# A change to a kernel

A Trainium2 kernel in Tile. Each change is traced through the code before it is run; then its result is given, and at the end why.

## The inputs

From the reference program:

~~~python
kernel_name = 'mk_seq_postln_d2_jaxref_r8_69c835'
~~~

The reference program's inputs, by name, type and shape:

~~~text
L0_attn_x: float32 [8, 256, 256]
L0_attn_W_Q: float32 [16, 128, 256]
L0_attn_W_K: float32 [16, 128, 256]
L0_attn_W_V: float32 [16, 128, 256]
L0_attn_W_O: float32 [16, 256, 128]
L0_ffn_gate_w: float32 [256, 32]
L0_ffn_wg: float32 [32, 256, 96]
L0_ffn_wu: float32 [32, 256, 96]
L0_ffn_wd: float32 [32, 96, 256]
L0_ffn_sg: float32 [256, 192]
L0_ffn_su: float32 [256, 192]
L0_ffn_sd: float32 [192, 256]
L1_attn_in_proj_w: float32 [1160, 256]
L1_attn_conv_w: float32 [640, 4]
L1_attn_conv_b: float32 [640]
L1_attn_dt_bias: float32 [8]
L1_attn_A_log: float32 [8]
L1_attn_D: float32 [8]
L1_attn_norm_w: float32 [512]
L1_attn_out_proj_w: float32 [256, 512]
L1_ffn_gate_w: float32 [16, 256]
L1_ffn_expert_up_w: float32 [16, 352, 256]
L1_ffn_expert_down_w: float32 [16, 256, 176]
L1_ffn_shared_up_w: float32 [704, 256]
L1_ffn_shared_down_w: float32 [256, 352]
~~~

## The kernel

This version passes the check below. Parts that the changes do not touch are left out, as marked.

~~~python
# ... lines 1 to 5 stand in the diff
from concourse import mybir
from concourse.masks import make_identity
from concourse._compat import with_exitstack
F32 = mybir.dt.float32
I32 = mybir.dt.int32
AF = mybir.ActivationFunctionType
ALU = mybir.AluOpType
AX = mybir.AxisListType
PSUM = bass.MemoryType.PSUM
P = 128
DM = 256
KC = DM // P
NB, SEQ = 8, 256
GT = 4
GN = GT * P
NG = NB * SEQ // GN
LN_EPS = 1e-5
NH = 16
QH = 4
NTOK = NB * SEQ
# ... lines 26 to 29 left out
class Moe:
    def __init__(self, name, n, f, top, halves):
        self.name, self.n, self.f, self.top = name, n, f, top
        self.halves, self.fh = halves, f // halves
        self.all = n + 2
        self.tiles = (NTOK * top - n) // P + n
        self.rows = n * NTOK + (self.tiles - NTOK * top // P) * P
        self.sure = -(-((NG - 1) * GN * top - n * (P - 1)) // P)
        self.per, self.dper = KC * 2 * f, halves * DM
NOWHERE = 1 << 20
ROW = DM + 2
M0 = Moe("m0", E0, F0, TOP0, 1)
M1 = Moe("m1", E1, F1, TOP1, 2)
ED = 512
HS, PD, ND = 8, 64, 64
PROJ = 2 * ED + 2 * ND + HS
RMS_EPS = 1e-6
CONV0, NORM0, DRES0, DTB0, ALOG0, NPAR = 0, 30, 34, 38, 46, 54
@with_exitstack
def kernel_body(
    ctx: ExitStack,
    tc: tile.TileContext,
    x_in: bass.AP,
    w_heads: bass.AP,
    w_v: bass.AP,
    gate0: bass.AP,
    w_gu0: bass.AP,
    w_dn0: bass.AP,
    w_in: bass.AP,
    w_out: bass.AP,
    params: bass.AP,
    gate1: bass.AP,
    w_gu1: bass.AP,
    w_dn1: bass.AP,
    out: bass.AP,
):
    nc = tc.nc
    const = ctx.enter_context(tc.tile_pool(name="const", bufs=1))
    xpool = ctx.enter_context(tc.tile_pool(name="x", bufs=1))
    small = ctx.enter_context(tc.tile_pool(name="small", bufs=3))
    psum = ctx.enter_context(tc.tile_pool(name="psum", bufs=2, space=PSUM))
    dram = ctx.enter_context(
        tc.tile_pool(name="dram", bufs=1, space=bass.MemoryType.DRAM)
    )
    BANKS = {"a": 3, "b": 2, "c": 2, "d": 1}
    def bank(tag, name):
        return psum.tile([P, 512], F32, name=name, tag=tag, bufs=BANKS[tag])
    x_rows = x_in.rearrange("b s d -> (b s) d")
    out_rows = out.rearrange("b s d -> (b s) d")
    def group_view(rows, g):
        return rows[g * GN : (g + 1) * GN, :].rearrange("(t p) d -> p t d", p=P)
    xg = []
    for g in range(NG):
        xt = xpool.tile([P, GT, DM], F32, name=f"x{g}", tag=f"x{g}")
        xg.append(xt)
    nc.sync.dma_start(xg[0], group_view(x_rows, 0))
    ident = const.tile([P, P], F32, name="ident", tag="ident")
    make_identity(nc, ident)
    cmask = const.tile([P, 3 * P], F32, name="cmask", tag="cmask")
    nc.gpsimd.memset(cmask, 0.0)
    tri = const.tile([P, 3 * P], F32, name="tri", tag="tri")
    nc.gpsimd.memset(tri, 1.0)
    for c in (0, 2):
        cols = slice(c * P, (c + 1) * P)
        nc.gpsimd.affine_select(
            out=cmask[:, cols], in_=cmask[:, cols], compare_op=ALU.is_ge,
            fill=-1e9, base=0, pattern=[[-1, P]], channel_multiplier=1,
        )
        nc.gpsimd.affine_select(
            out=tri[:, cols], in_=tri[:, cols], compare_op=ALU.is_ge,
            fill=0.0, base=0, pattern=[[1, P]], channel_multiplier=-1,
        )
    low = const.tile([P, 2 * P], F32, name="low", tag="low")
    nc.gpsimd.memset(low, 1.0)
    nc.gpsimd.affine_select(
        out=low[:, P:], in_=low[:, P:], compare_op=ALU.is_gt,
        fill=0.0, base=0, pattern=[[-1, P]], channel_multiplier=1,
    )
    ones = const.tile([P, P], F32, name="ones", tag="ones")
    nc.gpsimd.memset(ones, 1.0)
    root = const.tile([P, GT], F32, name="root", tag="root")
# ... lines 111 to 122 left out
    for m in (M0, M1):
        d = disp[m.name] = {}
        new = lambda shape, name, dt=F32: const.tile(
            shape, dt, name=f"{m.name}{name}", tag=f"{m.name}{name}"
# ... lines 127 to 148 left out
    def blank_buckets(m, blank):
        flat = disp[m.name]["xs"].rearrange("r d -> (r d)")
        many = blank.shape[1]
        total, step = m.rows * ROW, P * 60 * ROW
        for at in range(0, total, step):
# ... lines 154 to 165 left out
    w_gate1 = load_gate(gate1, E1, "w_gate1")
    def transposed_x(g, xtpool):
        xT = xtpool.tile([P, KC, GN], F32, name=f"xT{g}", tag="xT")
        for k in range(KC):
            ps = bank("a", f"xTp{g}_{k}")
            for t in range(GT):
                nc.tensor.transpose(
                    ps[:, t * P : (t + 1) * P], xg[g][:, t, k * P : (k + 1) * P], ident
                )
            nc.any.tensor_copy(xT[:, k, :], ps)
        return xT
    def layernorm(g, t):
        x = xg[g][:, t, :]
        st = small.tile([P, 6], F32, name="st", tag="st")
        nc.vector.bn_stats(st, x)
        mv = small.tile([P, 2], F32, name="mv", tag="mv")
        nc.vector.bn_aggr(mv, st)
        rstd = small.tile([P, 1], F32, name="rstd", tag="rstd")
        nc.vector.tensor_scalar_add(rstd, mv[:, 1:2], LN_EPS)
        nc.gpsimd.tensor_tensor(rstd, rstd, root[:, :1], ALU.pow)
        nc.vector.tensor_scalar(x, x, mv[:, 0:1], rstd, ALU.subtract, ALU.mult)
    SYNC, NOSYNC = (
# ... lines 188 to 190 left out
    def unordered(ins, key, done):
# ... lines 192 to 195 left out
        if len(done) > 1:
            tc.add_manual_dep(ins.ins, done[0].ins.name, NOSYNC, reason="behind the first")
        done.append(ins)
    def after_all(ins, first, done):
        if first is None:
            for w in done:
                tc.add_manual_dep(ins.ins, w.ins.name, SYNC, reason="reads what was written")
            return ins
        tc.add_manual_dep(ins.ins, first.ins.name, NOSYNC, reason="behind the first")
        return first
    def route(m, g, wgate, combine):
        d, n, top = disp[m.name], m.n, m.top
        xT = turned.tile([P, KC, GN], F32, name=f"{m.name}xT{g}", tag=f"xT{g}")
# ... lines 209 to 228 left out
        before = small.tile([P, GT, n], F32, name="before", tag="before", bufs=1)
# ... lines 230 to 245 left out
        wide = [P, top, GT, n]
# ... lines 247 to 257 left out
        each = small.tile(wide, F32, name="each", tag="each", bufs=1)
# ... lines 259 to 261 left out
        rows = small.tile([P, top, GT], I32, name=f"{m.name}rows", tag="rows", bufs=2)
# ... lines 263 to 268 left out
        for t in range(GT):
# ... lines 270 to 279 left out
            for k in range(top):
                ins = nc.gpsimd.indirect_dma_start(
# ... lines 282 to 288 left out
    def sure_tiles(m):
        d, n = disp[m.name], m.n
        d["before_last"] = len(d["scatters"])
        wide = [P, n, NTOK // P]
        cnt = bank("a", f"{m.name}cnt0")[:, :n]
        nc.tensor.matmul(cnt, lhsT=ones, rhs=d["run"], start=True, stop=True)
        over = small.tile(wide, F32, name="over", tag="each", bufs=1)
        nc.vector.tensor_tensor(
            over, cnt.unsqueeze(2).broadcast_to(wide),
            steps[:, 1:].unsqueeze(1).broadcast_to(wide), ALU.is_ge,
        )
        nt = small.tile([P, n], F32, name="nt", tag="nt", bufs=1)
        nc.vector.tensor_reduce(nt, over, AX.X, ALU.add)
        yield
        upto = small.tile([P, n], F32, name="upto", tag="upto", bufs=1)
        nc.vector.tensor_tensor_scan(upto, ones[:, :n], nt, 0.0, ALU.mult, ALU.add)
        done = small.tile([P, n], F32, name=f"{m.name}done", tag="done", bufs=1)
        d["done"] = done
        prev = small.tile([P, n], F32, name="prev", tag="prev", bufs=1)
        nc.vector.tensor_sub(prev, upto, nt)
        nc.vector.tensor_scalar_min(prev, prev, float(m.sure))
        nc.vector.tensor_scalar_min(done, upto, float(m.sure))
        nc.vector.tensor_sub(done, done, prev)
        yield from tile_table(m, 0, nt, upto, None)
    def other_tiles(m):
        d, n = disp[m.name], m.n
        wide = [P, n, NTOK // P]
# ... lines 316 to 335 left out
        off = small.tile([P, 1], F32, name="off", tag="off", bufs=1)
        nc.vector.tensor_reduce(off, cur, AX.X, ALU.add)
        yield from tile_table(m, 1, nt, upto, off)
    def tile_table(m, which, nt, upto, off):
# ... lines 340 to 342 left out
        col = small.tile([P, 4], F32, name="col", tag="col", bufs=1)
# ... lines 344 to 356 left out
        ps = bank("a", f"{m.name}tab{which}")
# ... lines 358 to 370 left out
    def load_weights(m, gu, dn, pool, lo, hi, parts, name):
        w = pool.tile([P, (hi - lo) * (m.per + m.dper)], F32, name=name, tag="w")
        at = (hi - lo) * m.per
# ... lines 374 to 383 left out
    class Experts:
        def __init__(self, m, sb):
            self.m, self.sb = m, sb
        def turned(self, x, name):
# ... lines 388 to 392 left out
            xT = self.sb.tile([P, KC, P], F32, name=f"{name}xT", tag="xT")
# ... lines 394 to 429 left out
        def shared(self, g, w, between=None):
# ... lines 431 to 434 left out
            for s in range(len(todo) + 2):
                if s < len(todo):
                    t, i = todo[s]
                    xT = disp[self.m.name]["xT"][g][:, :, t * P : (t + 1) * P]
# ... lines 439 to 442 left out
                if s >= 2 and s % 2 == 1:
                    t = todo[s - 2][0]
                    parts = [(hT.pop(s - 3), slice(0, 1)), (hT.pop(s - 2), slice(1, 2))]
# ... lines 446 to 450 left out
        def routed(self, w):
            m, d = self.m, disp[self.m.name]
            wgu, wdn = w
            rows, experts, xl, xT, h, hT = {}, {}, {}, {}, {}, {}
            first = {}
            why = "the table's entries are bounded by how it is made"
            MANY = 32
            def load(c, i, engine, top):
                which, at, end = (0, i, m.sure) if i < m.sure else (1, i - m.sure, m.tiles - m.sure)
                end = min(end, at + MANY)
                _, got = nc.values_load_multi_w_load_instructions(
# ... lines 462 to 464 left out
                return dict(zip(range(i, i + end - at), got))
            AHEAD = 8
            for s in range(-AHEAD, m.tiles + 2):
                i = s + AHEAD
                if i < m.tiles:
                    if i == m.sure:
                        while extras:
                            extra()
                    if i not in rows:
                        rows.update(load(1, i, mybir.EngineType.SP, m.rows - P))
                    xl[i] = self.sb.tile([P, ROW], F32, name=f"{m.name}xl{i}", tag="xl", bufs=14)
                    ins = nc.sync.dma_start(xl[i], d["xs"][bass.ds(rows[i], P), :])
                    part = i < m.sure
                    sent = d["scatters"][: d["before_last"]] if part else d["scatters"]
                    if part:
                        tc.declare_no_dep(
                            ins.ins, group=f"{m.name}xs", reason="rows of other tokens",
                            keep=[] if part in first else [w.ins for w in sent],
                        )
                    first[part] = after_all(ins, first.get(part), sent)
                i = s + 3
                if 0 <= i < m.tiles:
                    xT[i] = self.turned(xl[i], f"{m.name}{i}")
                i = s + 2
                if 0 <= i < m.tiles:
                    if i not in experts:
                        experts.update(load(0, i, mybir.EngineType.PE, m.n - 1))
                    h[i] = self.hidden(xT.pop(i), wgu, bass.ds(experts[i], 1), f"{m.name}{i}")
                i = s
                if 0 <= i < m.tiles:
                    hT[i] = self.turned_hidden(h.pop(i), f"{m.name}{i}")
                i = s - 2
                if 0 <= i < m.tiles:
                    y = self.down([(hT.pop(i), bass.ds(experts[i], 1))], wdn, f"{m.name}{i}")
                    row = xl.pop(i)
                    ys = self.sb.tile([P, DM], F32, name=f"{m.name}ys{i}", tag="ys", bufs=4)
                    nc.scalar.activation(ys, y, AF.Copy, scale=row[:, DM + 1 :])
                    ins = nc.gpsimd.indirect_dma_start(
                        out=d["ys"],
                        out_offset=bass.IndirectOffsetOnAxis(
                            ap=row[:, DM : DM + 1].bitcast(I32), axis=0
                        ),
                        in_=ys, in_offset=None, bounds_check=NTOK * m.top - 1, oob_is_err=False,
                    )
                    unordered(ins, f"{m.name}ys", d["results"])
                extra()
    def results(m, g, t):
        d, i = disp[m.name], g * GT + t
        gy = rowpool.tile([P, m.top, DM], F32, name=f"{m.name}gy{g}_{t}", tag="r")
        ins = nc.sync.dma_start(
            gy,
            d["ys"][i * P * m.top : (i + 1) * P * m.top, :].rearrange(
                "(p k) d -> p k d", k=m.top
            ),
# ... lines 519 to 529 stand in the diff
        for t in range(GT):
            best = small.tile([P, 8], F32, name="best", tag="best")
            nc.vector.max(best, scores[:, t, :n_exp])
            nc.vector.memset(best[:, top:], -1.0)
            nc.vector.match_replace(rest[:, t, :], best, scores[:, t, :], -2.0)
            if t % 2 == 1:
                yield
        mask = small.tile([P, GT, n_exp], F32, name="mask", tag="mask", bufs=1)
        nc.vector.tensor_single_scalar(mask, rest[:, :, :n_exp], -2.0, ALU.is_equal)
        cw = small.tile([P, GT, n_exp], F32, name="cw", tag="cw", bufs=1)
        nc.vector.tensor_mul(cw, scores[:, :, :n_exp], mask)
        tot = small.tile([P, GT], F32, name="tot", tag="tot")
        nc.vector.tensor_reduce(tot, cw, AX.X, ALU.add)
        nc.vector.tensor_scalar_add(tot, tot, 1e-20)
        nc.vector.reciprocal(tot, tot)
        nc.vector.tensor_mul(cw, cw, tot.unsqueeze(2).broadcast_to([P, GT, n_exp]))
        return cw, mask
    def combine0(lg):
        sc = small.tile([P, GT, E0 + 8 - TOP0], F32, name="sc0", tag="sc", bufs=1)
# ... lines 549 to 551 left out
        nc.scalar.activation(s, s, AF.Exp, scale=-1.0)
        yield
        nc.vector.tensor_scalar_add(s, s, 1.0)
        nc.vector.reciprocal(s, s)
        yield
        return (yield from top_weights(sc, E0, TOP0))
    def combine1(lg):
        wide = [P, GT, E1]
        mx = small.tile([P, GT], F32, name="mx", tag="mx")
        nc.vector.tensor_reduce(mx, lg, AX.X, ALU.max)
        ex = small.tile(wide, F32, name="ex", tag="ex", bufs=1)
        nc.vector.tensor_sub(ex, lg, mx.unsqueeze(2).broadcast_to(wide))
        nc.scalar.activation(ex, ex, AF.Exp)
        yield
        den = small.tile([P, GT], F32, name="den", tag="den")
        nc.vector.tensor_reduce(den, ex, AX.X, ALU.add)
        nc.vector.reciprocal(den, den)
        nc.vector.tensor_mul(ex, ex, den.unsqueeze(2).broadcast_to(wide))
        per = E1 // NGRP1
        gs = small.tile([P, GT, NGRP1 + 8 - TOPG1], F32, name="gs", tag="gs", bufs=1)
        nc.vector.memset(gs[:, :, NGRP1:], -1.0)
        nc.vector.tensor_reduce(
            gs[:, :, :NGRP1], ex.rearrange("p t (g e) -> p t g e", e=per), AX.X, ALU.max
        )
        gm = small.tile([P, GT, NGRP1 + 8 - TOPG1], F32, name="gm", tag="gm", bufs=1)
        for t in range(GT):
# ... lines 578 to 580 left out
            nc.vector.match_replace(gm[:, t, :], best, gs[:, t, :], 2.0)
        yield
        nc.vector.tensor_single_scalar(gm, gm, 1.5, ALU.is_gt)
        sc = small.tile([P, GT, E1 + 8 - TOP1], F32, name="sc1", tag="sc", bufs=1)
# ... lines 585 to 593 left out
    extras = []
    def extra():
        while extras:
            try:
                next(extras[0])
                return
            except StopIteration:
                extras.pop(0)
    SCALE = 1.0 / math.sqrt(P)
    w_head = {}
    turned = ctx.enter_context(tc.tile_pool(name="turned", bufs=1))
    rowpool = ctx.enter_context(tc.tile_pool(name="rows", bufs=4))
    wshared = ctx.enter_context(tc.tile_pool(name="wshared", bufs=1))
    with ExitStack() as st:
        xtpool = st.enter_context(tc.tile_pool(name="xT", bufs=2))
# ... lines 609 to 615 left out
        for q in range(NH // QH):
            at = NH * 6 * P + q * KC * QH * P
# ... lines 618 to 644 left out
        def project_qk(g, h, xT):
            got = []
            for i in range(2):
                ps = bank("a", f"qkp{g}_{h}_{i}")
                for k in range(KC):
                    at = (2 * i + k) * P
# ... lines 651 to 661 left out
        def probabilities(g, h, b, qT, kT):
            c0 = b * SEQ
# ... lines 664 to 674 left out
            total = small.tile([P, 2], F32, name=f"total{g}_{h}_{b}", tag="total")
            pr = pp.tile([P, 3 * P], F32, name=f"pr{g}_{h}_{b}", tag="pr", bufs=5)
            for i, cols in enumerate((slice(0, P), slice(P, 3 * P))):
                nc.vector.tensor_tensor_reduce(
                    out=neg[:, cols], in0=sc[:, cols], in1=cmask[:, cols],
                    scale=-SCALE, scalar=3.0e38, op0=ALU.add, op1=ALU.min,
                    accum_out=least[:, i : i + 1],
                )
                nc.scalar.activation(
                    pr[:, cols], neg[:, cols], AF.Exp, bias=least[:, i : i + 1],
                    scale=-1.0, accum_out=total[:, i : i + 1],
# ... lines 686 to 690 left out
        def attend(g, h, b, pr, vs, zps):
# ... lines 692 to 698 left out
            cols = slice((h % QH) * P, (h % QH + 1) * P)
# ... lines 700 to 720 left out
        for g in range(NG):
            xT = transposed_x(g, xtpool)
            waiting, zs, zps = [], [], None
            def second_half():
                nonlocal zs, zps
                h, b, pr, vs = waiting.pop(0)
# ... lines 727 to 729 left out
                if b == 1:
                    z = zp.tile([P, GN], F32, name=f"z{g}_{h}", tag="z")
                    nc.scalar.copy(z, zps)
                    zs.append(z)
# ... lines 734 to 736 left out
            for h in range(NH):
                if h % QH == 0:
                    vs = project_v(g, h // QH, xT)
                qT, kT = project_qk(g, h, xT)
                for b in range(2):
                    waiting.append((h, b, probabilities(g, h, b, qT, kT), vs))
                    if len(waiting) > LAG:
                        second_half()
                    extra()
            while waiting:
                second_half()
            extras.append(route(M0, g, w_gate0, combine0))
            if g == NG - 2:
                extras.append(sure_tiles(M0))
        extras.append(other_tiles(M0))
    sw = ctx.enter_context(tc.tile_pool(name="ssmw", bufs=1))
    par = sw.tile([P, NPAR], F32, name="par", tag="par")
    win = sw.tile([P, KC, PROJ], F32, name="win", tag="win")
    wout = sw.tile([P, ED // P, DM], F32, name="wout", tag="wout")
    a_neg = sw.tile([P, HS], F32, name="a_neg", tag="a_neg")
    def load_mixer():
        nc.sync.dma_start(par, params)
        nc.sync.dma_start(win, w_in)
        nc.sync.dma_start(wout, w_out)
    def mixer_weights():
        for j in range(ED // P):
            nc.vector.tensor_scalar_mul(
                wout[:, j, :], wout[:, j, :], par[:, NORM0 + j : NORM0 + j + 1]
            )
        nc.scalar.activation(a_neg, par[:, ALOG0 : ALOG0 + HS], AF.Exp)
        nc.vector.tensor_scalar_mul(a_neg, a_neg, -1.0)
    def mixture(m, gu, dn, wsh, early, late):
        with ExitStack() as st:
            sb = st.enter_context(tc.tile_pool(name=f"{m.name}sb", bufs=4))
            wpool = st.enter_context(tc.tile_pool(name=f"{m.name}w", bufs=1))
# ... lines 772 to 774 left out
                ex.shared(g, wsh)
            if m is M0:
                load_mixer()
            ex.routed(w)
            late(ex)
    first = {}
    def after0(ex):
        for g in range(NG - 1, NG):
            ex.shared(g, wsh0)
        mixer_weights()
        for t in range(3):
# ... lines 786 to 818 stand in the diff
                for k in range(KC):
                    nc.tensor.matmul(
                        ps[:, t * HS : (t + 1) * HS], lhsT=xT[:, k, t * P : (t + 1) * P],
# ... lines 822 to 828 stand in the diff
                par[:, DTB0 : DTB0 + HS].unsqueeze(1).broadcast_to(shape),
# ... lines 830 to 836 stand in the diff
            nc.vector.tensor_mul(z, z, u)
            z2 = new("dtz2")
            nc.vector.tensor_mul(z2, z, z)
            s = new("dts")
            nc.vector.tensor_scalar_mul(s, z2, 1.0 / 17.0)
            for k in (15, 13, 11, 9, 7, 5, 3):
                nc.vector.scalar_tensor_tensor(s, s, 1.0 / k, z2, ALU.add, ALU.mult)
            nc.vector.scalar_tensor_tensor(s, s, 1.0, z, ALU.add, ALU.mult)
            dt = new("dt")
            nc.vector.tensor_scalar_max(dt, v, 0.0)
            nc.vector.scalar_tensor_tensor(dt, s, 2.0, dt, ALU.mult, ALU.add)
# ... lines 848 to 1017 stand in the diff
        ahead = [results(M1, *at) for at in tiles[:3]]
        todo = iter(range(len(tiles)))
        def finish(n):
            for i in range(n):
                i = next(todo)
                g, t = tiles[i]
                combined(M1, g, t, ahead.pop(0))
                nc.sync.dma_start(out_rows[i * P : (i + 1) * P, :], xg[g][:, t, :])
                if i + 3 < len(tiles):
                    ahead.append(results(M1, *tiles[i + 3]))
        ex.shared(NG - 2, wsh1, lambda: finish(2))
        ex.shared(NG - 1, wsh1, lambda: finish(1))
        finish(GT)
    mixture(M1, w_gu1, w_dn1, wsh1, NG - 2, after1)
def _rows(w):
    return w.reshape(KC, P, w.shape[1]).transpose(1, 0, 2)
def _experts(wg, wu, wd, halves):
    n, _, f = wg.shape
    gu = np.concatenate([wg, wu], axis=2).reshape(n, KC, P, 2 * f).transpose(2, 0, 1, 3)
    dn = wd.reshape(n, halves, f // halves, DM).transpose(2, 0, 1, 3)
    return gu.reshape(P, -1), dn.reshape(f // halves, -1)
def _layouts(i):
    i = {k: np.asarray(v) for k, v in i.items()}
    heads = np.concatenate(
        [
            i["L0_attn_W_Q"].reshape(NH, P, KC, P).transpose(0, 3, 2, 1).reshape(NH, P, DM),
            i["L0_attn_W_K"].reshape(NH, P, KC, P).transpose(0, 3, 2, 1).reshape(NH, P, DM),
# ... lines 1045 to 1048 left out
    w_v = (
        i["L0_attn_W_V"].reshape(NH // QH, QH, P, KC, P).transpose(0, 4, 3, 1, 2)
        .reshape(NH // QH, P, KC, QH * P)
    )
    split = lambda w: w.reshape(DM, 2, -1).transpose(1, 0, 2)
    both = lambda a, b: np.concatenate([a, b], axis=0)
    gu0, dn0 = _experts(
        both(i["L0_ffn_wg"], split(i["L0_ffn_sg"])),
        both(i["L0_ffn_wu"], split(i["L0_ffn_su"])),
        both(i["L0_ffn_wd"], i["L0_ffn_sd"].reshape(2, F0, DM)), M0.halves,
    )
    up, down = i["L1_ffn_expert_up_w"].transpose(0, 2, 1), i["L1_ffn_expert_down_w"]
    sup, sdown = i["L1_ffn_shared_up_w"].T, i["L1_ffn_shared_down_w"]
    gu1, dn1 = _experts(
        both(up[:, :, :F1], split(sup[:, :SH1])), both(up[:, :, F1:], split(sup[:, SH1:])),
        both(down.transpose(0, 2, 1), sdown.T.reshape(2, F1, DM)), M1.halves,
    )
    conv = np.concatenate([i["L1_attn_conv_w"], i["L1_attn_conv_b"][:, None]], axis=1)
    params = np.zeros((P, NPAR), conv.dtype)
    for c in range(4):
        params[:, CONV0 + 5 * c : CONV0 + 5 * c + 5] = conv[c * P : (c + 1) * P]
    for c in range(2):
        at = CONV0 + 5 * (4 + c)
        params[:ND, at : at + 5] = conv[ED + c * ND : ED + (c + 1) * ND]
    params[:, NORM0 : NORM0 + 4] = i["L1_attn_norm_w"].reshape(4, P).T
    params[:, DRES0 : DRES0 + 4] = np.repeat(i["L1_attn_D"], PD).reshape(4, P).T
    params[:, DTB0 : DTB0 + HS] = i["L1_attn_dt_bias"][None, :]
    params[:, ALOG0 : ALOG0 + HS] = i["L1_attn_A_log"][None, :]
    return {
        "x": i["L0_attn_x"],
        "w_heads": heads,
        "w_v": w_v,
        "gate0": _rows(i["L0_ffn_gate_w"]),
        "w_gu0": gu0,
        "w_dn0": dn0,
        "w_in": _rows(i["L1_attn_in_proj_w"].T),
        "w_out": i["L1_attn_out_proj_w"].T.reshape(ED // P, P, DM).transpose(1, 0, 2),
        "params": params,
        "gate1": _rows(i["L1_ffn_gate_w"].T),
# ... lines 1088 to 1090 left out
def kernel(**inputs):
    import concourse.bacc as bacc
    from concourse.bass_utils import run_bass_kernel_spmd
    nc = bacc.Bacc("TRN2", target_bir_lowering=False, num_devices=1)
    arrays, args = {}, []
    for name, a in _layouts(inputs).items():
        a = np.ascontiguousarray(a)
        arrays[f"in_{name}"] = a
        args.append(
            nc.dram_tensor(
                f"in_{name}", a.shape, mybir.dt.from_np(a.dtype), kind="ExternalInput"
            ).ap()
        )
    args.append(nc.dram_tensor("out", (NB, SEQ, DM), F32, kind="ExternalOutput").ap())
# ... lines 1105 to 1107 left out
    return r.results[0]["out"]
~~~

## The check

Each version is built for the chip and then run in the instruction-level simulator with its race detector on. The run must end, and the outputs must be finite and agree with the reference within bounds. A version can fail by a data race, a semaphore race, a deadlock, NaN or inf, wrong values, a read of memory that it has not written, or a refusal by the build. The simulator fills memory that was never written with NaN and refuses most reads of bytes that still belong to an earlier tile. Tile gives a tile its slot at its first write; tiles of one tag take their slots in the order in which the code first writes them, while other ready work may be reordered; a deadlock over slots is found when the kernel is built.

## Change 1, to the kernel above

~~~diff
--- before.py
+++ after.py
@@ -1,5 +1,6 @@
 import math
 from contextlib import ExitStack
+from fractions import Fraction
 import numpy as np
 import concourse.bass as bass
 import concourse.tile as tile
@@ -519,11 +520,26 @@
         )
         d["first"] = after_all(ins, d["first"], d["results"])
         return gy
+    def normed(g, t):
+        x = xg[g][:, t, :]
+        st = small.tile([P, 6], F32, name="st", tag="st")
+        nc.vector.bn_stats(st, x)
+        mv = small.tile([P, 2], F32, name="mv", tag="mv")
+        nc.vector.bn_aggr(mv, st)
+        rstd = small.tile([P, 1], F32, name="rstd", tag="rstd")
+        nc.vector.tensor_scalar_add(rstd, mv[:, 1:2], LN_EPS)
+        nc.gpsimd.tensor_tensor(rstd, rstd, root[:, :1], ALU.pow)
+        off = small.tile([P, 1], F32, name="off", tag="lnoff")
+        nc.vector.scalar_tensor_tensor(off, mv[:, 0:1], -1.0, rstd, ALU.mult, ALU.mult)
+        nc.scalar.activation(x, x, AF.Identity, bias=off, scale=rstd)
     def combined(m, g, t, gy):
-        total = small.tile([P, DM], F32, name=f"{m.name}sum{g}_{t}", tag="each", bufs=1)
-        nc.vector.tensor_reduce(total, gy.rearrange("p k d -> p d k"), AX.X, ALU.add)
-        nc.vector.tensor_add(xg[g][:, t, :], xg[g][:, t, :], total)
-        layernorm(g, t)
+        half = m.top // 2
+        x = xg[g][:, t, :]
+        nc.vector.tensor_add(gy[:, :half, :], gy[:, :half, :], gy[:, half:, :])
+        nc.vector.tensor_add(x, x, gy[:, 0, :])
+        for k in range(1, half):
+            nc.vector.tensor_add(x, x, gy[:, k, :])
+        normed(g, t)
     def top_weights(scores, n_exp, top):
         width = n_exp + 8 - top
         rest = small.tile([P, GT, width], F32, name="rest", tag="rest", bufs=1)
@@ -786,33 +802,55 @@
             first[t] = results(M0, 0, t)
     mixture(M0, w_gu0, w_dn0, wsh0, NG - 1, after0)
     wsh1 = load_weights(M1, w_gu1, w_dn1, wshared, E1, E1 + 2, 1, "m1ws")
+    def weave(*parts):
+        live = [[Fraction(1, n), Fraction(1, n), gen] for n, gen in parts]
+        while live:
+            first = min(live, key=lambda p: p[0])
+            try:
+                next(first[2])
+                first[0] += first[1]
+                yield
+            except StopIteration:
+                live.remove(first)
     with ExitStack() as st:
         xtpool = st.enter_context(tc.tile_pool(name="xT1", bufs=2))
         act = st.enter_context(tc.tile_pool(name="ssma", bufs=1))
-        wk = st.enter_context(tc.tile_pool(name="ssmk", bufs=3))
-        def project(xT, col, n, name):
-            ps = bank("a", name)
+        wk = st.enter_context(tc.tile_pool(name="ssmk", bufs=2))
+        HB = 4
+        FRONT, BACK, COMBINE, ROUTE = 24, 38, 8, 22
+        dres = act.tile([P, ED // P, P], F32, name="dres", tag="dres")
+        for j in range(ED // P):
+            nc.vector.tensor_scalar_mul(
+                dres[:, j, :], ident, par[:, DRES0 + j : DRES0 + j + 1]
+            )
+        exps, silus = [], []
+        def curve(out, src, func, after, kept, **kw):
+            ins = nc.scalar.activation(out, src, func, **kw)
+            if after:
+                tc.add_manual_dep(
+                    ins.ins, after[-1].ins.name, NOSYNC, reason="one table after the other"
+                )
+            kept.append(ins)
+        def tap(n, i, k):
+            at = CONV0 + 5 * i + k
+            return par[:n, at : at + 1]
+        def convolved(g, xT, i):
+            ps = bank("a", f"cv{g}_{i}")
             for k in range(KC):
                 nc.tensor.matmul(
-                    ps[:n, :], lhsT=win[:, k, col : col + n], rhs=xT[:, k, :],
+                    ps, lhsT=win[:, k, ED + i * P : ED + (i + 1) * P], rhs=xT[:, k, :],
                     start=(k == 0), stop=(k == KC - 1),
                 )
-            return ps
-        def convolved(g, xT, i, n, dst):
-            ps = project(xT, ED + i * P if i < 5 else ED + 4 * P + ND, n, f"cv{g}_{i}")
-            pad = wk.tile([P, 2, SEQ + 3], F32, name=f"pad{g}_{i}", tag="pad", bufs=2)
-            nc.gpsimd.memset(pad[:n, :, 0:3], 0.0)
-            nc.scalar.copy(pad[:n, :, 3:], ps[:n, :].rearrange("p (b s) -> p b s", b=2))
-            cv = wk.tile([P, 2, SEQ], F32, name=f"conv{g}_{i}", tag="conv", bufs=2)
-            tap = lambda k: par[:n, CONV0 + 5 * i + k : CONV0 + 5 * i + k + 1]
-            nc.vector.tensor_scalar(
-                cv[:n], pad[:n, :, 0:SEQ], tap(0), tap(4), ALU.mult, ALU.add
-            )
-            for k in range(1, 4):
+            cv = wk.tile([P, 2, SEQ], F32, name=f"conv{g}_{i}", tag="conv")
+            v = ps.rearrange("p (b s) -> p b s", b=2)
+            nc.scalar.activation(cv, v, AF.Identity, bias=tap(P, i, 4), scale=tap(P, i, 3))
+            for k in (2, 1, 0):
+                late = 3 - k
                 nc.vector.scalar_tensor_tensor(
-                    cv[:n], pad[:n, :, k : k + SEQ], tap(k), cv[:n], ALU.mult, ALU.add
-                )
-            nc.scalar.activation(dst, cv[:n].rearrange("p b s -> p (b s)"), AF.Silu)
+                    cv[:, :, late:], v[:, :, : SEQ - late], tap(P, i, k), cv[:, :, late:],
+                    ALU.mult, ALU.add,
+                )
+            return cv.rearrange("p b s -> p (b s)")
         def time_steps(g, xT):
             ps = bank("a", f"dtp{g}")
             for t in range(GT):
@@ -822,7 +860,7 @@
                         rhs=win[:, k, PROJ - HS :], start=(k == 0), stop=(k == KC - 1),
                     )
             shape = [P, GT, HS]
-            new = lambda name: wk.tile(shape, F32, name=f"{name}{g}", tag=name, bufs=2)
+            new = lambda name: wk.tile(shape, F32, name=f"{name}{g}", tag=name)
             v = new("dtv")
             nc.vector.tensor_add(
                 v, ps[:, : GT * HS].rearrange("p (t h) -> p t h", h=HS),
@@ -830,7 +868,8 @@
             )
             u = new("dtu")
             nc.vector.scalar_tensor_tensor(u, v, -1.0, v, ALU.mult, ALU.max)
-            nc.scalar.activation(u, u, AF.Exp, scale=-1.0)
+            curve(u, u, AF.Exp, silus, exps, scale=-1.0)
+            yield
             z = new("dtz")
             nc.vector.tensor_scalar_add(z, u, 2.0)
             nc.vector.reciprocal(z, z)
@@ -848,170 +887,239 @@
             a = new("dta")
             nc.vector.tensor_mul(a, dt, a_neg.unsqueeze(1).broadcast_to(shape))
             return dt, a
-        def group(g):
-            xT = transposed_x(g, xtpool)
-            dt, a = time_steps(g, xT)
-            B = act.tile([ND, GN], F32, name=f"B{g}", tag="B", bufs=2)
-            C = act.tile([ND, GN], F32, name=f"C{g}", tag="C", bufs=2)
-            convolved(g, xT, 4, ND, B)
-            extra()
-            convolved(g, xT, 5, ND, C)
-            extra()
-            gms = []
+        got = {}
+        def front(g):
+            f = got[g] = {}
+            xT = xtpool.tile([P, KC, GN], F32, name=f"xT{g}", tag="xT")
+            for k in range(KC):
+                ps = bank("a", f"xTp{g}_{k}")
+                for t in range(GT):
+                    nc.tensor.transpose(
+                        ps[:, t * P : (t + 1) * P], xg[g][:, t, k * P : (k + 1) * P], ident
+                    )
+                nc.scalar.copy(xT[:, k, :], ps)
+                yield
+            dt, a = yield from time_steps(g, xT)
+            f["dt"] = dt
+            yield
+            ps = bank("a", f"edge{g}")[:, : GT * HS]
+            for t in range(GT):
+                nc.tensor.matmul(
+                    ps[:, t * HS : (t + 1) * HS],
+                    lhsT=tri[:, :P] if t % 2 else low[:, P:], rhs=a[:, t, :],
+                    start=True, stop=True,
+                )
+            edge = wk.tile([P, GT, HS], F32, name=f"edge{g}", tag="edge")
+            curve(edge.rearrange("p t h -> p (t h)"), ps, AF.Exp, silus, exps)
+            f["edge"] = edge
+            ddt = wk.tile([P, 2, HS], F32, name=f"ddt{g}", tag="ddt")
+            both = lambda x: x.rearrange("p (b t) h -> p b t h", t=2)[:, :, 0, :]
+            nc.vector.tensor_mul(ddt, both(dt), both(edge))
+            f["ddt"] = ddt
+            yield
+            f["e"] = {}
+            for t in range(GT):
+                for q in range(HS // HB):
+                    r = wk.tile([P, HB, P], F32, name=f"r{g}_{t}_{q}", tag="r")
+                    for i in range(HB):
+                        h = q * HB + i
+                        nc.scalar.activation(
+                            r[:, i, :], tri[:, :P], AF.Copy, scale=a[:, t, h : h + 1]
+                        )
+                    sg = bank("b", f"sg{g}_{t}_{q}")
+                    nc.tensor.matmul(
+                        sg, lhsT=low[:, P:], rhs=r.rearrange("p h s -> p (h s)"),
+                        start=True, stop=True,
+                    )
+                    e = act.tile([P, HB, P], F32, name=f"e{g}_{t}_{q}", tag="e", bufs=12)
+                    curve(e.rearrange("p h s -> p (h s)"), sg, AF.Exp, silus, exps)
+                    f["e"][t, q] = e
+                    yield
+            cv = convolved(g, xT, 4)
+            BC = []
+            for i in range(2):
+                x = act.tile([ND, GN], F32, name=f"{'BC'[i]}{g}", tag="BC"[i])
+                curve(x, cv[i * ND : (i + 1) * ND, :], AF.Silu, exps, silus)
+                BC.append(x)
+            B, C = BC
+            f["C"] = C
+            yield
+            f["h"] = []
+            for j in range(ED // P):
+                cv = convolved(g, xT, j)
+                h = act.tile([P, GN], F32, name=f"h{g}_{j}", tag="h", bufs=6)
+                curve(h, cv, AF.Silu, exps, silus)
+                f["h"].append(h)
+                yield
+            ps = bank("a", f"gmp{g}")
+            for t in range(GT):
+                cols = slice(t * P, (t + 1) * P)
+                nc.tensor.matmul(
+                    ps[:, cols], lhsT=B[:, cols], rhs=C[:, cols], start=True, stop=True
+                )
+            gm = act.tile([P, GT, P], F32, name=f"gm{g}", tag="gm")
+            nc.vector.tensor_mul(
+                gm, ps.rearrange("p (t s) -> p t s", t=GT),
+                tri[:, :P].unsqueeze(1).broadcast_to([P, GT, P]),
+            )
+            f["gm"] = gm
+            yield
+            ps = bank("a", f"Bp{g}")
             for b in range(2):
-                c0 = b * SEQ
-                ps = bank("a", f"gmp{g}_{b}")
-                nc.tensor.matmul(
-                    ps[:, : 2 * P], lhsT=B[:, c0 : c0 + P], rhs=C[:, c0 : c0 + SEQ],
-                    start=True, stop=True,
-                )
-                nc.tensor.matmul(
-                    ps[:, 2 * P : 3 * P], lhsT=B[:, c0 + P : c0 + SEQ],
-                    rhs=C[:, c0 + P : c0 + SEQ], start=True, stop=True,
-                )
-                gm = act.tile([P, 3 * P], F32, name=f"gm{g}_{b}", tag=f"gmat{b}", bufs=2)
-                nc.vector.tensor_mul(gm, tri, ps[:, : 3 * P])
-                gms.append(gm)
-            hs, gates = [], []
-            for j in range(ED // P):
-                h = act.tile([P, GN], F32, name=f"h{g}_{j}", tag=f"h{j}", bufs=2)
-                convolved(g, xT, j, P, h)
-                extra()
-                hs.append(h)
-            for j in range(ED // P):
-                gt = act.tile([P, GN], F32, name=f"gt{g}_{j}", tag=f"gt{j}", bufs=2)
-                nc.scalar.activation(gt, project(xT, j * P, P, f"gtp{g}_{j}"), AF.Silu)
-                gates.append(gt)
-                extra()
-            hdt = []
+                nc.tensor.transpose(
+                    ps[:, b * ND : (b + 1) * ND], B[:, 2 * b * P : (2 * b + 1) * P],
+                    ident[:ND, :ND],
+                )
+            Bt = act.tile([P, 2, ND], F32, name=f"Bt{g}", tag="Bt")
+            nc.scalar.copy(Bt.rearrange("p b n -> p (b n)"), ps[:, : 2 * ND])
+            f["Bt"] = Bt
+            yield
+            f["gate"] = []
             for t in range(GT):
-                ps = bank("a", f"hdp{g}_{t}")
-                for j in range(ED // P):
-                    nc.tensor.transpose(
-                        ps[:, j * P : (j + 1) * P], hs[j][:, t * P : (t + 1) * P], ident
+                ps = bank("a", f"gtp{g}_{t}")
+                for k in range(KC):
+                    nc.tensor.matmul(
+                        ps, lhsT=xT[:, k, t * P : (t + 1) * P], rhs=win[:, k, :ED],
+                        start=(k == 0), stop=(k == KC - 1),
                     )
-                hd = act.tile([P, HS, PD], F32, name=f"hd{g}_{t}", tag=f"hd{t}")
-                nc.vector.tensor_mul(
-                    hd, ps.rearrange("p (h d) -> p h d", d=PD),
-                    dt[:, t, :].unsqueeze(2).broadcast_to([P, HS, PD]),
-                )
-                hdt.append(hd)
-            def decayed(i, b):
-                t0 = 2 * b
-                r0 = wk.tile([P, P], F32, name=f"r0_{g}_{i}_{b}", tag="r0")
-                nc.vector.tensor_scalar_mul(r0, low[:, P:], a[:, t0, i : i + 1])
-                r1 = wk.tile([P, 2 * P], F32, name=f"r1_{g}_{i}_{b}", tag="r1")
-                nc.vector.tensor_scalar_mul(r1, low, a[:, t0 + 1, i : i + 1])
-                sg = bank("b", f"sg{g}_{i}_{b}")[:, : 3 * P]
-                nc.tensor.matmul(
-                    sg[:, : 2 * P], lhsT=r0, rhs=tri[:, : 2 * P], start=True, stop=False
-                )
-                nc.tensor.matmul(
-                    sg[:, P : 2 * P], lhsT=r1[:, :P], rhs=tri[:, :P], start=False, stop=True
-                )
-                nc.tensor.matmul(
-                    sg[:, 2 * P :], lhsT=r1[:, P:], rhs=tri[:, :P], start=True, stop=True
-                )
-                m = wk.tile([P, 3 * P], F32, name=f"m{g}_{i}_{b}", tag="m")
-                nc.scalar.activation(m, sg, AF.Exp)
-                nc.vector.tensor_mul(m, m, gms[b])
-                return m
-            yps = {}
-            def mixed(i, b, m):
-                j, at = divmod(i, 2)
-                if at == 0 and b == 0:
-                    yps[j] = bank("c", f"y{g}_{j}")
-                rows = slice(at * PD, (at + 1) * PD)
-                c0 = b * SEQ
-                nc.tensor.matmul(
-                    yps[j][rows, c0 : c0 + SEQ], lhsT=hdt[2 * b][:, i, :],
-                    rhs=m[:, : 2 * P], start=True, stop=False,
-                )
-                nc.tensor.matmul(
-                    yps[j][rows, c0 + P : c0 + SEQ], lhsT=hdt[2 * b + 1][:, i, :],
-                    rhs=m[:, 2 * P :], start=False, stop=True,
-                )
-                if at == 1 and b == 1:
+                gt = act.tile([P, ED], F32, name=f"gt{g}_{t}", tag="gt", bufs=6)
+                curve(gt, ps, AF.Silu, exps, silus)
+                f["gate"].append(gt)
+                yield
+        def back(g):
+            f = got.pop(g)
+            ms, hds, states, yfs, yfTs, rmss = {}, {}, {}, {}, {}, {}
+            for s in range(GT + 3):
+                t = s
+                if t < GT:
+                    ps = bank("b", f"hdp{g}_{t}")
+                    for j in range(ED // P):
+                        nc.tensor.transpose(
+                            ps[:, j * P : (j + 1) * P], f["h"][j][:, t * P : (t + 1) * P], ident
+                        )
+                    v = ps.rearrange("p (h d) -> p h d", d=PD)
+                    wide = [P, HS, PD]
+                    hd = act.tile(wide, F32, name=f"hd{g}_{t}", tag="hd", bufs=3)
+                    nc.vector.tensor_mul(hd, v, f["dt"][:, t, :].unsqueeze(2).broadcast_to(wide))
+                    hds[t] = hd
+                    if t % 2 == 0:
+                        hx = act.tile(wide, F32, name=f"hx{g}_{t}", tag="hx")
+                        nc.vector.tensor_mul(
+                            hx, v, f["ddt"][:, t // 2, :].unsqueeze(2).broadcast_to(wide)
+                        )
+                    yield
+                    for q in range(HS // HB):
+                        m = f["e"][t, q]
+                        nc.vector.tensor_mul(
+                            m, m, f["gm"][:, t : t + 1, :].broadcast_to([P, HB, P])
+                        )
+                        ms[t, q] = m
+                        yield
+                    if t % 2 == 0:
+                        ps = bank("d", f"Sp{g}_{t}")[:ND, :]
+                        nc.tensor.matmul(
+                            ps, lhsT=f["Bt"][:, t // 2, :], rhs=hx.rearrange("p h d -> p (h d)"),
+                            start=True, stop=True,
+                        )
+                        S = act.tile([ND, ED], F32, name=f"S{g}_{t}", tag="S")
+                        nc.scalar.copy(S, ps)
+                        states[t] = S
+                        yield
+                t = s - 1
+                if 0 <= t < GT:
+                    y = bank("c", f"y{g}_{t}")
+                    for j in range(ED // P):
+                        nc.tensor.matmul(
+                            y[:, j * P : (j + 1) * P], lhsT=f["h"][j][:, t * P : (t + 1) * P],
+                            rhs=dres[:, j, :], start=True, stop=False,
+                        )
+                    yield
+                    hd = hds.pop(t)
+                    for q in range(HS // HB):
+                        m = ms.pop((t, q))
+                        for i in range(HB):
+                            h = q * HB + i
+                            nc.tensor.matmul(
+                                y[:, h * PD : (h + 1) * PD], lhsT=m[:, i, :], rhs=hd[:, h, :],
+                                start=False, stop=True,
+                            )
+                        yield
+                    yf = act.tile([P, ED], F32, name=f"yf{g}_{t}", tag="yf", bufs=2)
+                    if t % 2:
+                        ps = bank("d", f"yo{g}_{t}")
+                        nc.tensor.matmul(
+                            ps, lhsT=f["C"][:, t * P : (t + 1) * P], rhs=states.pop(t - 1),
+                            start=True, stop=True,
+                        )
+                        nc.vector.tensor_mul(
+                            yf.rearrange("p (h d) -> p h d", d=PD),
+                            ps.rearrange("p (h d) -> p h d", d=PD),
+                            f["edge"][:, t, :].unsqueeze(2).broadcast_to([P, HS, PD]),
+                        )
+                        nc.vector.tensor_add(yf, yf, y)
+                        yield
+                        nc.vector.tensor_mul(yf, yf, f["gate"][t])
+                    else:
+                        nc.vector.tensor_mul(yf, y, f["gate"][t])
+                    yfs[t] = yf
+                    sq = wk.tile([P, ED], F32, name=f"sq{g}_{t}", tag="sq", bufs=1)
+                    rms = small.tile([P, 1], F32, name=f"rms{g}_{t}", tag="rms")
+                    nc.scalar.activation(sq, yf, AF.Square, accum_out=rms)
+                    nc.vector.tensor_scalar(rms, rms, 1.0 / ED, RMS_EPS, ALU.mult, ALU.add)
+                    nc.gpsimd.tensor_tensor(rms, rms, root[:, :1], ALU.pow)
+                    rmss[t] = rms
+                    yield
+                t = s - 2
+                if 0 <= t < GT:
+                    ps = bank("b", f"yfp{g}_{t}")
+                    yf = yfs.pop(t)
+                    for j in range(ED // P):
+                        cols = slice(j * P, (j + 1) * P)
+                        nc.tensor.transpose(ps[:, cols], yf[:, cols], ident)
+                    yfT = act.tile([P, ED // P, P], F32, name=f"yfT{g}_{t}", tag="yfT", bufs=2)
+                    nc.scalar.copy(yfT.rearrange("p j n -> p (j n)"), ps)
+                    yfTs[t] = yfT
+                    yield
+                t = s - 3
+                if 0 <= t < GT:
+                    yfT = yfTs.pop(t)
+                    ps = bank("a", f"out{g}_{t}")[:, :DM]
+                    for j in range(ED // P):
+                        nc.tensor.matmul(
+                            ps, lhsT=yfT[:, j, :], rhs=wout[:, j, :],
+                            start=(j == 0), stop=(j == ED // P - 1),
+                        )
                     nc.vector.scalar_tensor_tensor(
-                        hs[j], hs[j], par[:, DRES0 + j : DRES0 + j + 1], yps[j],
-                        ALU.mult, ALU.add,
+                        xg[g][:, t, :], ps, rmss.pop(t), xg[g][:, t, :], ALU.mult, ALU.add
                     )
-                    nc.vector.tensor_mul(hs[j], hs[j], gates[j])
-                    nc.scalar.activation(gates[j], hs[j], AF.Square)
-            waiting = []
-            for i in range(HS):
-                for b in range(2):
-                    waiting.append((i, b, decayed(i, b)))
-                    if len(waiting) > 2:
-                        mixed(*waiting.pop(0))
-                    extra()
-            while waiting:
-                mixed(*waiting.pop(0))
-            ps = bank("d", f"ssq{g}")
-            for t in range(GT):
-                for j in range(ED // P):
-                    nc.tensor.matmul(
-                        ps[:, t : t + 1], lhsT=gates[j][:, t * P : (t + 1) * P], rhs=ones[:, 0:1],
-                        start=(j == 0), stop=(j == ED // P - 1),
-                    )
-            rms = small.tile([P, GT], F32, name="rms", tag="rms")
-            nc.vector.tensor_scalar(
-                rms, ps[:, :GT], 1.0 / ED, RMS_EPS, ALU.mult, ALU.add
-            )
-            nc.gpsimd.tensor_tensor(rms, rms, root, ALU.pow)
-            for t in range(GT):
-                ps = bank("a", f"yo{g}_{t}")
-                for j in range(ED // P):
-                    nc.tensor.matmul(
-                        ps[:, :DM], lhsT=hs[j][:, t * P : (t + 1) * P], rhs=wout[:, j, :],
-                        start=(j == 0), stop=(j == ED // P - 1),
-                    )
-                nc.vector.scalar_tensor_tensor(
-                    xg[g][:, t, :], ps[:, :DM], rms[:, t : t + 1], xg[g][:, t, :],
-                    ALU.mult, ALU.add,
-                )
-                layernorm(g, t)
-        waits = {}
-        def fetch(g, t):
-            waits[g, t] = results(M0, g, t)
-        def combine(g, t):
-            combined(M0, g, t, waits.pop((g, t)))
-        for t in range(3):
-            waits[0, t] = first[t]
+                    normed(g, t)
+                    yield
+        waits = dict(((0, t), gy) for t, gy in first.items())
         def all_combined(g):
             for t in range(GT):
-                if (g, t) not in waits:
-                    fetch(g, t)
-                if t < GT - 1 and (g, t + 1) not in waits:
-                    fetch(g, t + 1)
+                for i in (t, t + 1):
+                    if i < GT and (g, i) not in waits:
+                        waits[g, i] = results(M0, g, i)
                 yield
-                combine(g, t)
+                combined(M0, g, t, waits.pop((g, t)))
                 yield
-        for _ in all_combined(0):
-            pass
-        pending = []
+        def take(*parts):
+            for _ in weave(*parts):
+                pass
+        take((COMBINE, all_combined(0)))
+        take((FRONT, front(0)), (COMBINE, all_combined(1)))
         for g in range(NG):
-            both = pending + ([all_combined(g + 1)] if g + 1 < NG else [])
-            pending = []
-            def turns(both=both):
-                while both:
-                    for x in list(both):
-                        try:
-                            next(x)
-                            yield
-                        except StopIteration:
-                            both.remove(x)
-            extras.append(turns())
-            group(g)
-            while extras:
-                extra()
-            pending.append(route(M1, g, w_gate1, combine1))
-            if g == NG - 2:
-                def and_table(r=pending.pop()):
-                    yield from r
-                    yield from sure_tiles(M1)
-                pending.append(and_table())
-        extras.extend(pending)
+            parts = [(BACK, back(g))]
+            if g + 1 < NG:
+                parts.append((FRONT, front(g + 1)))
+            if g + 2 < NG:
+                parts.append((COMBINE, all_combined(g + 2)))
+            if g > 0:
+                parts.append((ROUTE, route(M1, g - 1, w_gate1, combine1)))
+            take(*parts)
+            if g == NG - 1:
+                extras.append(sure_tiles(M1))
+        extras.append(route(M1, NG - 1, w_gate1, combine1))
         extras.append(other_tiles(M1))
     def after1(ex):
         tiles = [(g, t) for g in range(NG) for t in range(GT)]
~~~

### Trace

1. The hunks in order.
 - Import: `Fraction` is added.
 - `normed` is new: tag `lnoff`, and an in-place ScalarE Identity on `xg`. `combined` now folds `gy` in halves and no longer uses tag `each`.
 - `weave` is new. `wk` drops to bufs=2. `dres`, `curve` and `tap` are new. `convolved` loses its pad and its `n`, and takes 128 channels for `i = 4`.
 - `time_steps` becomes a generator whose Exp goes through `curve`.
 - `group` is replaced by `front` and `back`. Tags are `e` 12, `h` 6, `gt` 6, `hd` 3, `B`, `C`, `gm`, `Bt`, `hx`, `S` 1, `yf` 2 and `yfT` 2, over PSUM tags a=3, b=2, c=2, d=1. The driver loop is rewritten.
 - `_layouts` has no hunk.

2. `combined`: with an even `top`, `gy[:, :half] += gy[:, half:]` and then `half` adds into `x` give the full sum. An odd `top` would give mismatched shapes. TOP0 and TOP1 are on left-out lines, so this stays undecided. `normed` computes `rstd*x - mean*rstd`, which equals the old subtract and multiply. `off` is written before the activation reads it.

3. Yield counts. `front`: 2 (xT) + 1 + 1 (time steps) + 1 (edge) + 8 (e) + 1 (B, C) + 4 (h) + 1 (gm) + 1 (Bt) + 4 (gates) = 24, matching `FRONT = 24`. `back`: 14 for the t stage, 18 for y, 4 for yfT and 4 for out, giving 40 against `BACK = 38`. The constant only sets a rate, and `weave` runs each generator until `StopIteration`, so nothing is dropped.

4. Can `e` slots deadlock? Tile n of `front(g+1)` needs the slot of tile n-4 of group g. n=5 is written at front step 10, about back step 15.8, and `e(0,0)` is last read at back step 9. n=8 falls near back step 20.6, and `e(1,1)` is last read at step 18. Closed.

5. Can `h` and `C` deadlock? The third `h` of `front(g+1)` comes at front step 17 (about back 27), while `h[0]` of group g is last read by y(3) at back step 31. `C` of g+1 comes at front step 14 (about back 22), while the old C is read by `yo` for t=3 near step 34.
 These writes must wait, so the question is whether back steps 22 to 34 need anything they hold. The blocked Silus hold `conv` slots, and a blocked convolution may hold one bank of tag a. Back steps 31 to 34 use tags c and d, and `yf` for t=3 needs `yf` of t=1 released by `yfT(1)`, which uses tag b at step 29. The first tag-a tile of `back`, `out(0)`, has key 30/38 = 0.789, ahead of `gmp` at 19/24 = 0.792. `out(1)` may queue behind `gmp`, but `yo(3)` does not read its result. No cycle appears.

6. Can `curve` close a cycle? Each edge points to an earlier activation, of the other kind. The Exps of the next front follow the last gate Silu of the previous front, and no `curve` call is in `back`. Closed.

7. `convolved(g, xT, 4)`: lhsT is `win[:, k, ED + 4*P : ED + 5*P]`, which holds 64 B channels and then 64 C channels. The taps are `tap(P, 4, k)`, which is `par[:128, CONV0 + 20 + k]`. Who writes rows 64 to 127 of columns 20 to 24?
 `_layouts` starts from `np.zeros((P, NPAR), ...)`. `for c in range(4)` fills columns 0 to 19. Then `params[:ND, at : at + 5] = conv[ED + c * ND : ...]` fills rows 0 to 63 only, at columns 20 to 24 for B (c=0) and 25 to 29 for C (c=1). The NORM, DRES, DTB and ALOG writes start at column 30.
 So rows 64 to 127 of columns 20 to 24 are zero, and the C taps sit in columns 25 to 29, which nothing reads now. The old code read them through `convolved(g, xT, 5, ND, C)`.

8. Following that: for partitions 64 to 127, `cv = 0*v + 0`, and each later tap adds `v*0`. Silu(0) = 0, so `C` is zero for every token. `gmp` is then B·C = 0, so `gm` and every `m` are 0. `yo` is C times the state, also 0. The whole state-space part of the mixer vanishes, on every schedule. The values are finite and the memory is written, so no NaN and no refused read arises here.

9. The y bank. `back` issues four matmuls into `y[:, j*P:(j+1)*P]` with `start=True, stop=False`, then the head matmuls with `start=False`. PSUM, in the Trainium skill, has a start matmul clear the written bits of the whole 2 KiB bank in the quadrants it writes, not just its own columns.
 j=0 sets columns 0 to 127, and j=1 clears those bits and sets 128 to 255. After j=3 only columns 384 to 511 are set. Heads 0 to 5 (columns 0 to 383) therefore overwrite the D·h term, and only heads 6 and 7 add to it. The removed code finished each group before another start touched the same bank and quadrant.
 With `m = 0` from step 8, columns 0 to 383 become plain zero. This is a second, independent loss of values.

10. Operands elsewhere. The convolution reads PSUM as its one PSUM tensor, with `cv` in SBUF. `nc.vector.tensor_add(yf, yf, y)` and the final residual update also have one PSUM input each. GpSimd `pow` works on SBUF `rms`. The `Bp` transpose of `[64, 128]` uses `ident[:ND, :ND]`. The edge factors are right: `low[:, P:]` sums strictly later tokens for even t, and `tri[:, :P]` sums up to the token for odd t.

11. Space. `act` goes from about 54 to about 74.5 KiB and `wk` from about 19 to about 12 KiB, roughly 14 KiB of growth. The other live pools depend on F1 and left-out lines, so the total cannot be formed.

12. Weighing. The zero C taps are certain from printed host code and printed slices. The bank-wide clear of the written bits independently loses D·h in six of eight heads. The zero C taps leave `rms` finite through `RMS_EPS`, and change the residual, the layer norm and the second routing. No race or slot cycle was found ahead of them. The remaining doubt is an unseen space total or an odd `top`, either of which would stop the build first. The forecast is finite but wrong output.

Verdict before the run: it gives wrong values (chance of passing: 3 in 100).

### Result

The version deadlocked.

~~~text
DeadlockException: Deadlock detected!
Tile gs_11277 (needed by I-11278, InstMemset from kernel.py::588) is waiting for a slot of tag 'gs' (without tag= or offset=, a tile's tag is its name) of pool 'small' (bufs=1); all of that tag's slots are held by gs_10598.
Tile sc1_11313 (needed by I-11314, InstMemset from kernel.py::601) is waiting for a slot of tag 'sc' of pool 'small' (bufs=1); all of that tag's slots are held by sc1_10634.
Tile y0_3_10367 (needed by I-10368, InstMatmult from kernel.py::1032) is waiting for a slot of tag 'c' of pool 'psum' (bufs=2); all of that tag's slots are held by y0_1_10168, y0_2_10273.
Tile S0_2_10157 (needed by I-10158, InstTensorCopy from kernel.py::1025) is waiting for a slot of tag 'S' of pool 'ssma' (bufs=1); all of that tag's slots are held by S0_0_10013.
Tile yo0_1_10191 (needed by I-10192, InstMatmult from kernel.py::1050) is waiting for a slot of tag 'd' of pool 'psum' (bufs=1); all of that tag's slots are held by Sp0_2_10155.
Tile C1_10257 (needed by I-10258, InstActivation from kernel.py::828) is waiting for a slot of tag 'C' of pool 'ssma' (bufs=1); all of that tag's slots are held by C0_9883.
Tile conv1_3_10316 (needed by I-10317, InstActivation from kernel.py::846) is waiting for a slot of tag 'conv' of pool 'ssmk' (bufs=2); all of that tag's slots are held by conv1_2_10295, conv1_4_10250.
Tile h1_2_10300 (needed by I-10301, InstActivation from kernel.py::828) is waiting for a slot of tag 'h' of pool 'ssma' (bufs=6); all of that tag's slots are held by h0_0_9893, h0_1_9905, h0_2_9915, h0_3_9925, h1_0_10268, h1_1_10286.
If the tiles on a line above must be live at the same time, raise bufs= for their tag or give some of them another tag.
  line 1213, in kernel: with tile.TileContext(nc) as tc:
~~~

## Trying a fix

The message closes on tags `S` and `d`. `Sp0_2` holds the one bank of `d` until its copy writes `S0_2`. That copy waits for the slot of `S0_0`, which `yo0_1` must still read, and `yo0_1` waits for `d`. In `back`, step s=2 writes the state of t=2 before the y stage of t=1 reads the state of t=0. The added loop order sets this off; the lines for `y0_3`, `C1`, `conv1_3` and `h1_2` wait behind it. One repair is to read the old state before the next is made. Moving the state block behind the y stage does so without the space a second `S` would take. Steps 7 and 9 found two value faults, mended too: C taps laid out for 128 channels, and one start per y bank.

~~~diff
--- before.py
+++ after.py
@@ -1016,14 +1016,4 @@
                         ms[t, q] = m
                         yield
-                    if t % 2 == 0:
-                        ps = bank("d", f"Sp{g}_{t}")[:ND, :]
-                        nc.tensor.matmul(
-                            ps, lhsT=f["Bt"][:, t // 2, :], rhs=hx.rearrange("p h d -> p (h d)"),
-                            start=True, stop=True,
-                        )
-                        S = act.tile([ND, ED], F32, name=f"S{g}_{t}", tag="S")
-                        nc.scalar.copy(S, ps)
-                        states[t] = S
-                        yield
                 t = s - 1
                 if 0 <= t < GT:
@@ -1032,5 +1022,5 @@
                         nc.tensor.matmul(
                             y[:, j * P : (j + 1) * P], lhsT=f["h"][j][:, t * P : (t + 1) * P],
-                            rhs=dres[:, j, :], start=True, stop=False,
+                            rhs=dres[:, j, :], start=(j == 0), stop=False,
                         )
                     yield
@@ -1042,5 +1032,5 @@
                             nc.tensor.matmul(
                                 y[:, h * PD : (h + 1) * PD], lhsT=m[:, i, :], rhs=hd[:, h, :],
-                                start=False, stop=True,
+                                start=False, stop=(h == HS - 1),
                             )
                         yield
@@ -1069,4 +1059,15 @@
                     nc.gpsimd.tensor_tensor(rms, rms, root[:, :1], ALU.pow)
                     rmss[t] = rms
+                    yield
+                t = s
+                if t < GT and t % 2 == 0:
+                    ps = bank("d", f"Sp{g}_{t}")[:ND, :]
+                    nc.tensor.matmul(
+                        ps, lhsT=f["Bt"][:, t // 2, :], rhs=hx.rearrange("p h d -> p (h d)"),
+                        start=True, stop=True,
+                    )
+                    S = act.tile([ND, ED], F32, name=f"S{g}_{t}", tag="S")
+                    nc.scalar.copy(S, ps)
+                    states[t] = S
                     yield
                 t = s - 2
@@ -1174,9 +1175,6 @@
     conv = np.concatenate([i["L1_attn_conv_w"], i["L1_attn_conv_b"][:, None]], axis=1)
     params = np.zeros((P, NPAR), conv.dtype)
-    for c in range(4):
+    for c in range(5):
         params[:, CONV0 + 5 * c : CONV0 + 5 * c + 5] = conv[c * P : (c + 1) * P]
-    for c in range(2):
-        at = CONV0 + 5 * (4 + c)
-        params[:ND, at : at + 5] = conv[ED + c * ND : ED + (c + 1) * ND]
     params[:, NORM0 : NORM0 + 4] = i["L1_attn_norm_w"].reshape(4, P).T
     params[:, DRES0 : DRES0 + 4] = np.repeat(i["L1_attn_D"], PD).reshape(4, P).T
~~~

The order on `d` becomes `Sp0_0`, `yo0_1`, `Sp0_2`, `yo0_3`, so `S0_2` waits only for a read already traced and one slot suffices. `C1` and `h1_2` still wait for later steps of `back`, but those need nothing they hold. The conv rows are 512 + 128 = 640, five full blocks. Risks are the unseen space total, which the patch leaves unchanged, an undiscovered slot cycle, and the order of table and route in `extras`. Chance of passing: 72 in 100.

The patched version passed the check.

The run confirms that the old place of the state block made the cycle, since no other hunk of the patch moves a tile or changes a slot count; the patched version was not run on a chip. For the check it cures the fault, with one slot in `S`. It gives up `Sp0_2` running ahead of `yo0_1`, an overlap that a second `S` slot would keep at a cost in space. No run tested alone the hunks for the C taps, `start=(j == 0)` and `stop=(h == HS - 1)`, so no run shows that any one of the three is needed.

## Why change 1 failed

The deciding rule comes from the message and the statement of the check: a tag's slots are taken in code order of first write, and a slot stays held until its readers are done. The removed `group` kept no state from one chunk to the next. It had no tag `S`, and its only tile of tag `d` was `bank("d", f"ssq{g}")`, once per group, so no evacuation of `d` waited for another user of it.

On a chip. The build stops while the instructions are being ordered, so no program exists and nothing reaches a chip.

The trace in hindsight. Step 5 went wrong. It asked only about back steps 22 to 34, said that steps 31 to 34 "use tags c and d", and ended "No cycle appears". Step 1 had listed `S` with one slot and d=1, but no step ran those two tags together. By the trace's own yield count, `Sp0_2` and `S0_2` fall at back step 15 and `yo0_1` at step 19, before the window examined. Writing down the holder of `S` and of `d` at those two steps would have closed the loop. Step 12's "No race or slot cycle was found" rests on that gap, and its forecast of "finite but wrong output" was false: the build stopped first, and for neither of the two reasons that it left open.

Steps 7 and 8 (zero C taps) and step 9 (a start matmul clearing the bank's written bits under heads 0 to 5) agree with the code and with the Trainium skill's page on PSUM. The build stopped before any values were computed, so no run showed either. The patched version has neither: `for c in range(5)` fills all 128 rows of each block of taps, and only the j=0 matmul of a y bank has `start` set.

To carry over. When different kinds of tile share a tag, write out the holders of its slots in code order, and do the same for the tags that its tiles are evacuated into. Then check that, when all slots of the shared tag are held, the evacuations that would free one do not all wait for work that itself needs a slot of that tag. With one slot, as in `d` here, a single such wait is enough for a deadlock.
